# A change to a kernel

A Trainium2 kernel in raw Bass. Each change is traced through the code before it is run; then its result is given, and at the end why.

## The inputs

The reference program's inputs, by name, type and shape:

~~~text
x: float32 [1024, 512]
src: int32 [16384]
dst: int32 [16384]
L0_gnn_Wq: float32 [512, 512]
L0_gnn_bq: float32 [512]
L0_gnn_Wk: float32 [512, 512]
L0_gnn_bk: float32 [512]
L0_gnn_Wv: float32 [512, 512]
L0_gnn_bv: float32 [512]
L0_mix_W_in: float32 [512, 512]
L0_mix_b_in: float32 [512]
L0_mix_W_q: float32 [64, 4]
L0_mix_W_k: float32 [64, 4]
L0_mix_W_v: float32 [64, 64]
L0_mix_W_out: float32 [512, 512]
L0_mix_b_out: float32 [512]
L0_ffn_weight: float32 [512, 512]
L0_ffn_bias: float32 [512]
L1_gnn_Wq: float32 [2, 512, 512]
L1_gnn_bq: float32 [2, 512]
L1_gnn_Wk: float32 [2, 512, 512]
L1_gnn_Wv: float32 [2, 512, 512]
L1_gnn_Wo: float32 [2, 512, 512]
L1_gnn_bo: float32 [2, 512]
L1_gnn_W1: float32 [2, 256, 512]
L1_gnn_b1: float32 [2, 256]
L1_gnn_W2: float32 [2, 512, 256]
L1_gnn_b2: float32 [2, 512]
L1_gnn_g1: float32 [2, 512]
L1_gnn_beta1: float32 [2, 512]
L1_gnn_g2: float32 [2, 512]
L1_gnn_beta2: float32 [2, 512]
L1_gnn_ln_g: float32 [512]
L1_gnn_ln_b: float32 [512]
L1_mix_Wqkv: float32 [512, 1536]
L1_mix_Wout: float32 [512, 512]
L1_mix_bout: float32 [512]
L1_ffn_and_w1: float32 [160, 160]
L1_ffn_and_b1: float32 [160]
L1_ffn_and_w2: float32 [160, 160]
L1_ffn_and_b2: float32 [160]
L1_ffn_or_w1: float32 [160, 160]
L1_ffn_or_b1: float32 [160]
L1_ffn_or_w2: float32 [160, 160]
L1_ffn_or_b2: float32 [160]
L1_ffn_xor_w1: float32 [160, 160]
L1_ffn_xor_b1: float32 [160]
L1_ffn_xor_w2: float32 [160, 160]
L1_ffn_xor_b2: float32 [160]
~~~

## The kernel

This version passes the check below. Parts that the changes do not touch are left out, as marked.

~~~python
import numpy as np
import concourse.bass as bass
from concourse import mybir
from contextlib import ExitStack
N = 1024
D = 512
E = 16384
P = 128
TT = N // P
FC = D // P
EC = E // P
H = 8
DH = D // H
R = 4
L = 2
# ... lines 16 to 19 left out
EPS = 1e-5
NO_EDGE = -1e30
# ... lines 22 to 105 left out
        for step, i in attention_order():
# ... lines 107 to 148 left out
def build(nc, a, out):
# ... lines 150 to 154 left out
    with ctx:
        def sb(name, shape, dt=fp32):
            return ctx.enter_context(nc.sbuf_tensor(name, shape, dt))
        def sem(name):
            return ctx.enter_context(nc.semaphore(name))
        X = sb("X", [P, TT, D])
        xn_at = nc.sbuf_base
        XN = sb("XN", [P, TT, D])
        xt_at = nc.sbuf_base
        XT = sb("XT", [P, FC, N])
# ... lines 165 to 168 left out
        KR = sb("KR", [P, 2, N])
        KS0 = nc.alloc_sbuf_tensor_at("KS0", [P, 2, N], fp32r, offset=ks_at)
        ag_at = nc.sbuf_base
        AG = sb("AG", [P, FC, N])
# ... lines 173 to 178 left out
        SM = sb("SM", [P, 2, N])
# ... lines 180 to 188 left out
        st = sb("st", [P, TT, 6])
        mv = sb("mv", [P, TT, 2])
        rstd = sb("rstd", [P, TT])
# ... lines 192 to 195 left out
        bns = sb("bns", [P, 8])
# ... lines 197 to 199 left out
        ag, kr = flat(AG), flat(KR)
# ... lines 201 to 252 left out
        ucol, wcol, crow = rl[:, 8:12], bns[:, 0:4], bns[:]
# ... lines 254 to 269 left out
        zT = SM[:, 0, :]
        PTr = PT[:, 0:8192].rearrange("p (b e s n) -> p b e s n", b=2, e=2, s=TT)
        SMs = [SM[:, 0, :], SM[:, 1, :], PT[:, 8192:9216], PT[:, 9216:10240]]
        GV = XN
# ... lines 274 to 278 left out
        YS = SM[:].rearrange("p a b -> p (a b)")
# ... lines 280 to 283 left out
        W1r = nc.alloc_sbuf_tensor_at("W1r", [P, 3 * GE], fp32r, offset=qs_at + 4 * 512)
        bits = ag[:, 0:512].rearrange("p (t j n) -> p t j n", t=TT, j=4)
        m16 = ag[:, 512:544].rearrange("p (t j) -> p t j", t=TT)
        i16 = ag[:, 544:560]
        i16m = ag[:, 560:576]
        flags = ag[:, 576:608].rearrange("p (t j) -> p t j", t=TT)
        ysel = ag[:, 608:656].rearrange("p (t r k) -> p t r k", t=TT, r=2)
        pick = ag[:, 656:680].rearrange("p (t k) -> p t k", t=TT)
        res = ag[:, 688:704].rearrange("p (t r) -> p t r", t=TT)
# ... lines 293 to 298 stand in the diff
        w_loaded = [sem(f"w_loaded{s}") for s in range(WSLOTS)]
        row_loaded = [sem(f"row_loaded{s}") for s in range(2)]
        x_loaded = [sem(f"x_loaded{j}") for j in range(4)]
        idx_loaded, cols_loaded, bd_loaded, nib_loaded = (
            sem(n) for n in ("idx_loaded", "cols_loaded", "bd_loaded", "nib_loaded"))
        const_made, bd_cleared, blk_made, i16_made = (
            sem(n) for n in ("const_made", "bd_cleared", "blk_made", "i16_made"))
        pool_link, dve_link = sem("pool_link"), sem("dve_link")
        bounds_made, onehot_ready, onehot_used, mm_bounds = (
            sem(n) for n in ("bounds_made", "onehot_ready", "onehot_used", "minmax_made"))
        sums_made, bnd_made = sem("prefix_sums_made"), sem("bnd_made")
        wqn_loaded, wkn_loaded, bias_rows_loaded, wcol_made, ucol_made = (
            sem(n) for n in ("wqn_loaded", "wkn_loaded", "bias_rows_loaded", "wcol_made", "ucol_made"))
        v_loaded, mixrows_loaded, ones_row_made, x_var, x_std, x_shift_made = (
            sem(n) for n in ("v_loaded", "mixrows_loaded", "ones_row_made", "x_var", "x_std", "x_shift_made"))
        wq_rounded, m_rounded, m0_split, wv_rounded, wv_split, x0_rounded, keys_normed = (
            sem(n) for n in ("wq_rounded", "m_rounded", "m0_split", "wv_rounded", "wv_split", "x0_rounded", "keys_normed"))
        counts_floored, logs_taken, mask_made = sem("counts_floored"), sem("logs_taken"), sem("mask_made")
        negm_made, masked0, probs0 = sem("negm_made"), sem("masked0"), sem("probs0")
        rows_normed, var_ready, std_ready = sem("rows_normed"), sem("var_ready"), sem("std_ready")
        keys_max_ready, keys_exp, queries_shifted, queries_exp, queries_normed = (
            sem(n) for n in ("keys_max_ready", "keys_exp", "queries_shifted", "queries_exp", "queries_normed"))
        x2_var, x2_std, x2_shift_made = (sem(n) for n in ("x2_var", "x2_std", "x2_shift_made"))
        wstat, wsign, wmean, ffn_row = sem("w_sums"), sem("w_signs"), sem("w_mean"), sem("ffn_row_used")
        kneg, kexp, x1_biased = sem("min_ready"), sem("elu_exp"), sem("x1_biased")
        probs, recips, bn_ready, state_ready, act_chunk_ready = (
            sem(n) for n in ("probs", "recips", "bn_ready", "state_ready", "act_chunk_ready"))
        q_rounded, q_split, k_rounded, sel_made = (sem(n) for n in ("q_rounded", "q_split", "k_rounded", "sel_made"))
        v0_rounded, q0_rounded, p0_rounded = (sem(n) for n in ("v0_rounded", "q0_rounded", "p0_rounded"))
        xT_rounded, w_rounded, w_split, x_whole, ffn_made, ffn_added, z_cleared = (
            sem(n) for n in ("xT_rounded", "w_rounded", "w_split", "x_whole", "ffn_made", "ffn_added", "z_cleared"))
# ... lines 330 to 335 stand in the diff
        def evacuated(name, i):
            engine = JOBS[INDEX[(name, i)]][1]
            return {"dve": dve_evacuated, "act": act_evacuated, "dve_xT": xT_evacuated}[engine], EVAC_COUNT[(name, i)]
        def full(eng, name, i):
            eng.wait_ge(psum_full, INDEX[(name, i)] + 1)
            return slot_of(name, i)
        def done(eng, name, i):
            eng.wait_ge(*evacuated(name, i))
# ... lines 344 to 352 left out
        def row_ready(eng, name):
            n = ROWS.index(name)
            eng.wait_ge(row_loaded[n % 2], 16 * (n // 2 + 1))
# ... lines 356 to 367 left out
        for l in range(L):
            LAST_USE.update({f"gv{l}": (f"gv{l}", 3), f"gq{l}": (f"q{l}g", H - 1), f"gk{l}": (f"k{l}g", 3),
                             f"go{l}": (f"wo{l}", 3), f"w12{l}": (f"f{l}", 3)})
        block = ctx.enter_context(nc.Block())
        @block.sync
        def _(sp):
            sp.dma_start(idx_i, a["idx"]).then_inc(idx_loaded, 16)
            def load_row(n):
                sp.dma_start(BC[:, n % 2, :], a["rows"][n:n + 1, :].broadcast_to([P, D])).then_inc(row_loaded[n % 2], 16)
# ... lines 377 to 388 left out
            for j in range(4):
                sp.dma_start(X[:, 2 * j:2 * j + 2, :], x_v[:, 2 * j:2 * j + 2, :]).then_inc(x_loaded[j], 16)
            sp.dma_start(bias_rows, a["brows"].unsqueeze(0).broadcast_to([P, 2, D])).then_inc(bias_rows_loaded, 16)
# ... lines 392 to 403 left out
            sp.wait_ge(psum_full, INDEX[(f"rsum_bc{L - 1}g", H // 2 - 1)] + 1)
# ... lines 405 to 418 left out
            sp.dma_start(b2bc, a["nb2"].broadcast_to([P, 3])).then_inc(nib_loaded, 16)
            sp.wait_ge(stored, 32)
        @block.gpsimd
        def _(pool):
            links = [0]
            def link(ins):
                links[0] += 1
                ins.then_inc(pool_link, 1)
                pool.wait_ge(pool_link, links[0])
# ... lines 428 to 471 left out
            def add_ffn(j):
                xs = X[:, 2 * j:2 * j + 2, :]
                pool.wait_ge(ffn_made, j + 1)
                nc.gpsimd.tensor_tensor(xs, xs, SM[:, j % 2, :].rearrange("p (t d) -> p t d", t=2), ALU.add).then_inc(ffn_added, 1)
            def rest_of_weight(n):
                name = SPLIT_WEIGHTS[n]
                pool.wait_ge(w_rounded, n + 1)
                nc.gpsimd.tensor_tensor(WL[WSLOT[name]][:], wtile(name), ROUNDED[name][:].bitcast(fp32),
                                        ALU.subtract).then_inc(w_split, 1)
# ... lines 481 to 544 left out
        def _(act):
# ... lines 546 to 549 left out
            def take_std(n, c0=0, c1=TT):
                act.wait_ge(var_ready, n)
                nc.scalar.activation(rstd[:, c0:c1], rstd[:, c0:c1], ACT.Sqrt).then_inc(std_ready, 1)
# ... lines 553 to 562 left out
            for at, name in ((0, "mk"), (64, "mq")):
                for e in range(2):
                    dst = bd_flat[e * DH:(e + 1) * DH, at + R * e:at + R * e + 4 * 104].rearrange("p (c x) -> p c x", x=104)[:, :, 0:R]
                    act.dma_start(dst, a[name].unsqueeze(1).broadcast_to([DH, FC, R])).then_inc(bd_loaded, 16)
            for e in range(2):
                act.dma_start(bdv[e * DH:(e + 1) * DH, e * DH:(e + 1) * DH], a["mv"]).then_inc(bd_loaded, 16)
            src = full(act, "wqk", 0)
            nc.scalar.activation(wqkR[:, :, 0:96], src[:, 0:384].rearrange("p (c n) -> p c n", c=FC), ACT.Copy).then_inc(wq_rounded, 1)
            for hf in range(2):
                half = slice(hf * 4, hf * 4 + 4)
                act.wait_ge(x_var, hf + 1)
                nc.scalar.activation(rstd[:, half], rstd[:, half], ACT.Sqrt).then_inc(x_std, 1)
                act.wait_ge(x_shift_made, hf + 1)
                for t in range(hf * 4, hf * 4 + 4):
                    nc.scalar.activation(XN[:, t, :], X[:, t, :], ACT.Identity, bias=xshift[:, t:t + 1],
                                         scale=rstd[:, t:t + 1]).then_inc(rows_normed, 1)
            act.wait_ge(wcol_made, 1)
            nc.scalar.activation(wqkR[:, :, 96], wcol, ACT.Copy).then_inc(wq_rounded, 1)
            for j in range(2):
                src = full(act, "M", j)
                nc.scalar.activation(MR[:, 2 * j:2 * j + 2, :], src.rearrange("p (c n) -> p c n", c=2), ACT.Copy,
                                     scale=float(D) ** -0.5).then_inc(m_rounded, 1)
            for j in range(4):
                src = full(act, "xT0", j).rearrange("p (c n) -> p c n", c=FC)
                nc.scalar.activation(X0R[:, :, 2 * j * P:2 * (j + 1) * P], src, ACT.Copy).then_inc(x0_rounded, 1)
            copy_out(bcol, "b0", 0, lambda s: s[0:97, 0:1])
            act.wait_ge(v_loaded, 16)
            nc.scalar.activation(WVR[:], wv0, ACT.Copy).then_inc(wv_rounded, 1)
            src = full(act, "kq", 0)
            done(act, "b0", 0)
            nc.scalar.activation(kqT, src[0:97, :], ACT.Identity, bias=bcol, scale=1.0).then_inc(act_evacuated, 1)
            act.wait_ge(keys_max_ready, 1)
            nc.scalar.activation(kqT[0:32, :], kqT[0:32, :], ACT.Exp, bias=kmax, scale=1.0, accum_out=ksum).then_inc(keys_exp, 1)
            def round_query(i):
                src = full(act, "q0", i)
                act.wait_ge(ucol_made, 1)
                nc.scalar.activation(Q0R[:, i, :], src, ACT.Identity, bias=ucol[:, i:i + 1],
                                     scale=1.0).then_inc(q0_rounded, 1)
# ... lines 601 to 607 left out
            nc.scalar.activation(kx, src[0:32, 0:D], ACT.Copy, scale=krec).then_inc(act_evacuated, 1)
            copy_out(qsT[0:32, :], "qsT", 0, lambda s: s[0:32, :])
            four32 = lambda s: s[:, 0:128].rearrange("p (c n) -> p c n", c=FC)
            for t in range(TT):
                copy_out(MASK[:, t, :], "counts", t)
                for name, i in BETWEEN[t]:
# ... lines 614 to 619 left out
                    elif name == "v0":
                        src = full(act, "v0", i).rearrange("p (t d) -> p t d", t=2)
                        nc.scalar.activation(V0R[:, 2 * i:2 * i + 2, :], src, ACT.Copy).then_inc(v0_rounded, 1)
# ... lines 623 to 627 left out
            for n in range(TT + LAG0 + 1):
# ... lines 629 to 631 left out
                if n >= 1 and n - 1 < TT:
                    i = n - 1
                    act.wait_ge(masked0, i + 1)
                    nc.scalar.activation(SM[:, i % 2, :], SM[:, i % 2, :], ACT.Exp, bias=nm[:, i:i + 1], scale=-1.0,
                                         accum_out=ls[:, 0, i:i + 1]).then_inc(probs0, 1)
                i = n - LAG0
                if 0 <= i < TT:
# ... lines 639 to 641 left out
                    nc.scalar.activation(P0R[:].rearrange("p s n -> p (s n)"), src, ACT.Copy).then_inc(p0_rounded, 1)
                if n == TT:
                    act.wait_ge(wmean, 1)
                    wf = wtile("ffn")
                    nc.scalar.activation(WL[WSLOT["ffn"]][:], wf, ACT.Sign, bias=tiny[:, 2:3], scale=1.0).then_inc(wsign, 1)
# ... lines 647 to 654 left out
            def normalise_pair(j):
                pair = slice(2 * j, 2 * j + 2)
                act.wait_ge(x2_var, j + 1)
                nc.scalar.activation(rstd[:, pair], rstd[:, pair], ACT.Sqrt).then_inc(x2_std, 1)
                act.wait_ge(x2_shift_made, j + 1)
                for t in (2 * j, 2 * j + 1):
                    nc.scalar.activation(XN[:, t, :], X[:, t, :], ACT.Identity, bias=xshift[:, t:t + 1],
                                         scale=rstd[:, t:t + 1]).then_inc(rows_normed, 1)
            def elu_exp(j):
                act.wait_ge(kneg, j + 1)
                nc.scalar.activation(SM[:, j % 2, :], SM[:, j % 2, :], ACT.Exp).then_inc(kexp, 1)
# ... lines 666 to 682 left out
            for j in range(4):
                act.wait_ge(kneg, j + 5)
                nc.scalar.activation(SM[:, j % 2, :], SM[:, j % 2, :], ACT.Exp).then_inc(kexp, 1)
# ... lines 686 to 688 left out
            for j in range(2):
                src = slot_of("mixM1", j).rearrange("p (t d) -> p t d", t=2)
                nc.scalar.activation(M1R[:, 2 * j:2 * j + 2, :], src, ACT.Copy).then_inc(m1_rounded, 1)
            copy_out(GV[:, 2:4, :], "gv0", 1, lambda s: s.rearrange("p (t d) -> p t d", t=2))
            for j in range(FC):
                done(act, "zb", j)
                nc.scalar.activation(Q1R[:, j, :], QT1[:, j, :], ACT.Copy).then_inc(q1_scaled_rounded, 1)
            copy_out(GV[:, 6:8, :], "gv0", 3, lambda s: s.rearrange("p (t d) -> p t d", t=2))
            for l in range(L):
                for j in (1, 3) if l else ():
                    copy_out(GV[:, 2 * j:2 * j + 2, :], f"gv{l}", j, lambda s: s.rearrange("p (t d) -> p t d", t=2))
                def exp_unit(n):
                    act.wait_ge(*evacuated(f"score{l}g", n))
# ... lines 702 to 704 left out
                    nc.scalar.activation(SMs[n % SMB], SMs[n % SMB], ACT.Exp, bias=nm[:, n % 8:n % 8 + 1], scale=-1.0,
                                         accum_out=ls[:, pair % 2, 2 * t + e:2 * t + e + 1]).then_inc(probs, 1)
# ... lines 707 to 712 left out
                for step, n in attention_order():
                    if step == "q":
# ... lines 715 to 717 left out
                        nc.scalar.activation(QS[:, n % 2, 0, :], QF[:], ACT.Copy).then_inc(q_rounded, 1)
                    elif step == "k":
                        if n >= 2:
                            act.wait_ge(psum_full, INDEX[(f"score{l}g", 16 * n - 17)] + 1)
                        elif n == 1:
                            act.wait_ge(*pt_free)
                        src = full(act, f"k{l}g", n)
                        nc.scalar.activation(KS[n % 2][:, 0, :], src, ACT.Copy).then_inc(k_rounded, 1)
                    elif step == "score" and n >= 1:
                        exp_until(n - 1)
                    elif step == "turn":
                        exp_until(n)
                        if n % 2 == 1:
# ... lines 731 to 749 stand in the diff
                                     scale=sumc[:, 0, t:t + 1]).then_inc(out_summed, 1)
            o_v = out.rearrange("(t p) d -> p t d", p=P)
            act.wait_ge(out_summed, TT)
            act.dma_start(o_v[:, :, 112:D], X[:, :, 112:D]).then_inc(stored, 16)
            copy_out(FT[:, N:2 * N], "fT", 1)
            for i in range(1, 2 * HG, 2):
                src = full(act, "hid", i)
                nc.scalar.activation(HT[0:GU, i // 2, N:2 * N], src[0:GU, :], ACT.Relu).then_inc(act_evacuated, 1)
            copy_out(YS[:, N:2 * N], "y", 1)
            act.wait_ge(nibbles_added, 1)
            act.dma_start(o_v[:, :, 0:112], X[:, :, 0:112]).then_inc(stored, 16)
            act.wait_ge(stored, 32)
        @block.vector
        def _(dve):
            links = [0]
            def link(ins):
                links[0] += 1
                ins.then_inc(dve_link, 1)
                dve.wait_ge(dve_link, links[0])
            rounds = [0]
            def var(n_cols, first=0):
                rounds[0] += 1
                nc.vector.tensor_scalar(rstd[:, first:n_cols], mv[:, first:n_cols, 1], EPS, None, ALU.add).then_inc(var_ready, 1)
            def inverse(n_cols, first=0):
                dve.wait_ge(std_ready, rounds[0])
                link(nc.vector.reciprocal(rstd[:, first:n_cols], rstd[:, first:n_cols]))
            def std(n_cols, first=0):
                var(n_cols, first)
                inverse(n_cols, first)
            def row_stats(t, src):
                link(nc.vector.bn_stats(st[:, t, :], src))
                nc.vector.bn_aggr(mv[:, t, :], st[:, t, :]).then_inc(dve_link, 1)
                links[0] += 1
            def stats_of(sources):
                sums = {}
                for t in range(TT + 1):
                    if t < TT:
                        nc.vector.bn_stats(st[:, t, :], sources(t)).then_inc(dve_link, 1)
                        links[0] += 1
                        sums[t] = links[0]
                    if t >= 1:
                        dve.wait_ge(dve_link, sums[t - 1])
                        nc.vector.bn_aggr(mv[:, t - 1, :], st[:, t - 1, :]).then_inc(dve_link, 1)
                        links[0] += 1
            def normalise(*tiles):
                for t in tiles:
                    nc.vector.tensor_scalar(XN1[:, t, :], X[:, t, :], mv[:, t, 0:1], rstd[:, t:t + 1],
                                            ALU.subtract, ALU.mult).then_inc(rows_normed, 1)
# ... lines 798 to 801 left out
            two = lambda s: s.rearrange("p (t d) -> p t d", t=2)
            def rest_of_xT(n, j):
# ... lines 804 to 806 left out
                nc.vector.tensor_tensor(XTL[:, :, js], src, XTR[:, :, js].bitcast(fp32), ALU.subtract).then_inc(xT_evacuated, 1)
# ... lines 808 to 813 left out
            nc.vector.tensor_reduce(cmin, drow_f, AX.X, ALU.min)
            link(nc.vector.tensor_reduce(cmax, drow_f, AX.X, ALU.max))
            nc.vector.tensor_copy(cm8[:, 0:8], cmin.broadcast_to([P, 8]))
            nc.vector.tensor_copy(cm8[:, 8:16], cmax.broadcast_to([P, 8])).then_inc(mm_bounds, 1)
# ... lines 818 to 821 left out
            dve.wait_ge(*evacuated("bounds", 0))
# ... lines 823 to 833 left out
            dve.wait_ge(*evacuated("before", 0))
# ... lines 835 to 844 left out
            for hf in range(2):
# ... lines 846 to 850 left out
                nc.vector.tensor_scalar(rstd[:, half], mv[:, half, 1], EPS, None, ALU.add).then_inc(x_var, 1)
# ... lines 852 to 856 left out
            nc.vector.tensor_tensor(wqkL[:, :, 0:96], src[:, 0:384].rearrange("p (c n) -> p c n", c=FC),
                                    wqkR[:, :, 0:96].bitcast(fp32), ALU.subtract).then_inc(dve_evacuated, 1)
# ... lines 859 to 867 left out
            nc.vector.tensor_tensor(wqkL[:, :, 96], wcol, wqkR[:, :, 96].bitcast(fp32), ALU.subtract).then_inc(wcol_made, 1)
            for j in range(2):
                src = full(dve, "M", j).rearrange("p (c n) -> p c n", c=2)
                dve.wait_ge(m_rounded, j + 1)
                nc.vector.scalar_tensor_tensor(ML[:, 2 * j:2 * j + 2, :], src, float(D) ** -0.5,
                                               MR[:, 2 * j:2 * j + 2, :].bitcast(fp32), ALU.mult, ALU.subtract).then_inc(dve_evacuated, 1)
            for j in range(4):
# ... lines 875 to 877 left out
                nc.vector.tensor_tensor(X0L[:, :, js], src, X0R[:, :, js].bitcast(fp32), ALU.subtract).then_inc(dve_evacuated, 1)
            def between(name, i):
                if name == "v0":
                    src = two(full(dve, "v0", i))
                    dve.wait_ge(v0_rounded, i + 1)
                    nc.vector.tensor_tensor(V0L[:, 2 * i:2 * i + 2, :], src, V0R[:, 2 * i:2 * i + 2, :].bitcast(fp32),
                                            ALU.subtract).then_inc(dve_evacuated, 1)
                elif name == "q0":
                    src = full(dve, "q0", i)
                    dve.wait_ge(q0_rounded, i + 1)
                    nc.vector.scalar_tensor_tensor(Q0L[:, i, :], src, ucol[:, i:i + 1], Q0R[:, i, :].bitcast(fp32),
                                                   ALU.add, ALU.subtract).then_inc(dve_evacuated, 1)
# ... lines 890 to 893 left out
                elif name == "mixout":
                    src = two(full(dve, "mixout", i))
                    nc.vector.tensor_tensor(X[:, 2 * i:2 * i + 2, :], src, X[:, 2 * i:2 * i + 2, :], ALU.add).then_inc(dve_evacuated, 1)
# ... lines 897 to 904 left out
            nc.vector.tensor_tensor(WVL[:], wv0, WVR[:].bitcast(fp32), ALU.subtract).then_inc(wv_split, 1)
            done(dve, "kq", 0)
            nc.vector.tensor_reduce(kmax, kqT[0:32, :], AX.X, ALU.max, negate=True).then_inc(keys_max_ready, 1)
# ... lines 908 to 913 left out
            nc.vector.tensor_tensor(q4, l4, qm.rearrange("p (t h) -> p t h", t=TT).unsqueeze(3).broadcast_to([P, TT, H, R]),
                                    ALU.subtract).then_inc(queries_shifted, 1)
# ... lines 916 to 944 left out
            for n in range(TT + LAG0 + 1):
                if n == 6:
# ... lines 947 to 949 left out
                    nc.vector.tensor_reduce(tiny[:, 1:2], wfl, AX.X, ALU.add, apply_absolute_value=True).then_inc(wstat, 1)
# ... lines 951 to 954 left out
                if n < TT:
# ... lines 956 to 958 left out
                    else:
                        dve.wait_ge(*evacuated("adjT", 7))
                    nc.vector.scalar_tensor_tensor(SM[:, n % 2, :], src, crow[:, n:n + 1], adj0[:, n, :],
                                                   ALU.add, ALU.mult).then_inc(dve_evacuated, 1)
                    dve.wait_ge(*evacuated("score0", n))
                    dve.wait_ge(negm_made, n + 1)
                    nc.vector.tensor_tensor_reduce(out=SM[:, n % 2, :], in0=SM[:, n % 2, :], in1=negm[:, n % 2, :],
                                                   scale=-1.0, scalar=3e38, op0=ALU.add, op1=ALU.min,
                                                   accum_out=nm[:, n:n + 1]).then_inc(masked0, 1)
                i = n - LAG0
                if 0 <= i < TT:
                    src = full(dve, "turn0", i)
                    dve.wait_ge(p0_rounded, i + 1)
                    nc.vector.tensor_tensor(P0L[:].rearrange("p s n -> p (s n)"), src,
                                            P0R[:].rearrange("p s n -> p (s n)").bitcast(fp32), ALU.subtract).then_inc(dve_evacuated, 1)
# ... lines 974 to 977 left out
                if i >= 0:
# ... lines 979 to 983 left out
                    dve.wait_ge(*evacuated("attn0", i))
                    row_stats(i, X[:, i, :])
                    dve.wait_ge(dve_link, links[0])
# ... lines 987 to 999 left out
            def ffn_stats(j):
# ... lines 1001 to 1004 left out
                dve.wait_ge(dve_link, links[0])
                nc.vector.tensor_scalar(rstd[:, pair], mv[:, pair, 1], EPS, None, ALU.add).then_inc(x2_var, 1)
                dve.wait_ge(x2_std, j + 1)
                link(nc.vector.reciprocal(rstd[:, pair], rstd[:, pair]))
                nc.vector.scalar_tensor_tensor(xshift[:, pair], mv[:, pair, 0], -1.0, rstd[:, pair],
                                               ALU.mult, ALU.mult).then_inc(x2_shift_made, 1)
            def ffn_out(j):
                y = two(SM[:, j % 2, :])
                src = two(full(dve, "ffn", j))
                if j == 0:
                    dve.wait_ge(*evacuated("wsum", 0))
# ... lines 1016 to 1018 left out
                dve.wait_ge(*evacuated("ffn", j))
                link(nc.vector.tensor_scalar(y, y, -1.0, 1.0, ALU.max, ALU.min))
                link(nc.vector.tensor_scalar(y, y, 7.0, MAGIC, ALU.mult, ALU.add))
                nc.vector.tensor_scalar(y, y, MAGIC, 1.0 / 7.0, ALU.subtract, ALU.mult).then_inc(ffn_made, 1)
            def elu1(dst, name, j, n):
                src = full(dve, name, j)
                nc.vector.tensor_scalar(SM[:, n % 2, :], src, 0.0, None, ALU.min).then_inc(kneg, 1)
                dve.wait_ge(kexp, n + 1)
                nc.vector.scalar_tensor_tensor(dst, src, 0.0, SM[:, n % 2, :], ALU.max, ALU.add).then_inc(dve_evacuated, 1)
# ... lines 1028 to 1047 left out
            blk4 = blk.unsqueeze(1).broadcast_to([P, FC, P])
# ... lines 1049 to 1055 left out
            for j in range(2):
                src = two(full(dve, "mixM1", j))
                dve.wait_ge(m1_rounded, j + 1)
                nc.vector.tensor_tensor(M1L[:, 2 * j:2 * j + 2, :], src, M1R[:, 2 * j:2 * j + 2, :].bitcast(fp32),
                                        ALU.subtract).then_inc(dve_evacuated, 1)
# ... lines 1061 to 1064 left out
            copy_out(GV[:, 0:2, :], "gv0", 0, two)
            for j in range(4):
                src = full(dve, "zb", j)
                nc.vector.tensor_tensor(QT1[:, j, :], QT1[:, j, :], src, ALU.mult).then_inc(dve_evacuated, 1)
            for j in range(4):
                dve.wait_ge(q1_scaled_rounded, j + 1)
                nc.vector.tensor_tensor(Q1L[:, j, :], QT1[:, j, :], Q1R[:, j, :].bitcast(fp32), ALU.subtract).then_inc(q1_scaled_split, 1)
            copy_out(GV[:, 4:6, :], "gv0", 2, two)
            dve.wait_ge(x1_biased, TT)
# ... lines 1074 to 1080 stand in the diff
                                                   ALU.add, ALU.add).then_inc(dve_evacuated, 1)
                    done(dve, name, c)
                    nc.vector.bn_stats(st[:, 2 * c, :], XT[:, c, 0:D])
# ... lines 1084 to 1092 stand in the diff
                link(nc.vector.tensor_tensor(shift, mv[:, c0:c1, 0], scale, ALU.mult))
                nc.vector.tensor_tensor(shift, col(be)[:, c0:c1], shift, ALU.subtract).then_inc(bn_ready, 1)
# ... lines 1095 to 1101 stand in the diff
            for l in range(L):
                if l:
                    for j in (0, 2):
                        copy_out(GV[:, 2 * j:2 * j + 2, :], f"gv{l}", j, two)
                for step, n in attention_order():
                    if step == "q":
                        if n or l:
                            dve.wait_ge(q_rounded, H * l + n)
                            dve.wait_ge(q_split, H * l + n)
# ... lines 1111 to 1113 left out
                    elif step == "k":
                        src = full(dve, f"k{l}g", n)
                        dve.wait_ge(k_rounded, H // 2 * l + n + 1)
                        nc.vector.tensor_tensor(KS[n % 2][:, 1, :], src, KS[n % 2][:, 0, :].bitcast(fp32),
                                                ALU.subtract).then_inc(dve_evacuated, 1)
                    elif step == "score":
# ... lines 1120 to 1124 left out
                        nc.vector.tensor_tensor_reduce(out=SMs[n % SMB], in0=src, in1=MASK[:, unit(n)[2], :],
                                                       scale=-1.0, scalar=-0.1 * NO_EDGE, op0=ALU.add, op1=ALU.min,
                                                       accum_out=nm[:, n % 8:n % 8 + 1]).then_inc(dve_evacuated, 1)
                    elif step == "turn":
                        if n % 2 == 0:
                            turned(dve, copy_out, l, n)
                    elif step == "rsum":
# ... lines 1132 to 1137 left out
                        nc.vector.tensor_tensor(rT[32:48, :], src[0:16, 0:P], rT[0:16, :].bitcast(fp32),
                                                ALU.subtract).then_inc(dve_evacuated, 1)
                    elif step == "rsum_bc":
                        done(dve, f"agg{l}g", 4 * n + 3)
                        src = full(dve, f"rsum_bc{l}g", n)
                        nc.vector.tensor_tensor(AG[:, n, :], AG[:, n, :], src, ALU.mult).then_inc(dve_evacuated, 1)
                    if step == "turn" and n % 16 == 15:
                        dve.wait_ge(probs, UNITS * l + n + 1)
                        if n > 16 or l:
# ... lines 1147 to 1170 stand in the diff
                    if t % 2 == 0:
# ... lines 1172 to 1208 stand in the diff
            link(nc.vector.tensor_scalar(b0, m16, 0.0, None, ALU.is_lt))
            nc.vector.scalar_tensor_tensor(F6[:, :, :, 0], m16[:, :, 0:2], 16.0, b0[:, :, 0:2], ALU.add, ALU.mult)
            nc.vector.scalar_tensor_tensor(F6[:, :, :, 1], m16[:, :, 2:4], 16.0, b0[:, :, 2:4], ALU.add, ALU.mult)
            for r in range(2):
                nc.vector.tensor_copy(F6[:, :, r, 2:4], XN[:, :, 2:4])
                last = nc.vector.tensor_copy(F6[:, :, r, 4:5], XN[:, :, 1:2])
            link(last)
            f6 = F6.rearrange("p t r j -> p (t r) j")
            nc.vector.tensor_copy(Fr[:, :, 64:70], f6)
# ... lines 1218 to 1224 stand in the diff
            nc.vector.tensor_tensor(act_on.unsqueeze(2), pick[:, :, 2:3], flags[:, :, 3:4], ALU.max)
            link(nc.vector.tensor_scalar(pick[:, :, 2:3], pick[:, :, 2:3], 0.5, None, ALU.is_lt))
            link(nc.vector.tensor_tensor(act_on.unsqueeze(2), act_on.unsqueeze(2), flags[:, :, 0:1], ALU.mult))
            for i in range(0, 2 * HG, 2):
                src = full(dve, "hid", i)
                nc.vector.tensor_scalar(HT[0:GU, i // 2, 0:N], src[0:GU, :], 0.0, None, ALU.max).then_inc(dve_evacuated, 1)
            copy_out(YS[:, 0:N], "y", 0)
            ykf = yk.rearrange("p t r k -> p (t r) k")
            for j in range(2):
                src = full(dve, "yT", j)
                nc.vector.tensor_reduce(ykf[:, j * TT:(j + 1) * TT, :],
                                        src.rearrange("p (n g k) -> p n k g", n=TT, g=HG)[:, :, 0:3, :],
                                        AX.X, ALU.add).then_inc(dve_evacuated, 1)
            dve.wait_ge(nib_loaded, 16 * NIB_LOADS)
            done(dve, "yT", 1)
            link(nc.vector.tensor_tensor(ykf, ykf, b2bc.unsqueeze(1).broadcast_to([P, 2 * TT, 3]), ALU.add))
# ... lines 1241 to 1244 left out
            link(nc.vector.tensor_reduce(resf, ysel.rearrange("p t r k -> p (t r) k"), AX.X, ALU.add))
            link(nc.vector.tensor_scalar(resf, resf, 0.0, 15.0, ALU.max, ALU.min))
            link(nc.vector.tensor_scalar(resf, resf, MAGIC, MAGIC, ALU.add, ALU.subtract))
            onef = oneh.rearrange("p t r n -> p (t r) n")
            link(nc.vector.tensor_tensor(onef, resf.unsqueeze(2).broadcast_to([P, 2 * TT, 16]),
                                         i16.unsqueeze(1).broadcast_to([P, 2 * TT, 16]), ALU.is_equal))
            onet = oneh.rearrange("p t r n -> p t (r n)")
            link(nc.vector.scalar_tensor_tensor(onet, onet, 2.0, act_on.unsqueeze(2).broadcast_to([P, TT, 32]),
                                                ALU.mult, ALU.mult))
            dve.wait_ge(out_summed, TT)
            nc.vector.tensor_tensor(X[:, :, 80:112], X[:, :, 80:112], onet, ALU.add).then_inc(nibbles_added, 1)
        @block.tensor
        def _(pe):
            waited = {}
            def wait(s, v):
                if waited.get(id(s), 0) < v:
                    pe.wait_ge(s, v)
                    waited[id(s)] = v
            def begin(name, i):
                j = INDEX[(name, i)]
                if j >= 4:
                    wait(*evacuated(*JOBS[j - 4][0]))
                return slot_of(name, i)
            def need(name, *idx):
                for i in idx:
                    wait(*evacuated(name, i))
# ... lines 1271 to 1319 left out
            def split_weight(name):
                wait(w_split, SPLIT_WEIGHTS.index(name) + 1)
# ... lines 1322 to 1338 left out
            def mixer_step(name, i):
# ... lines 1340 to 1372 left out
                elif name == "kq":
                    need("wqk", 0)
                    wait(wcol_made, 2)
# ... lines 1376 to 1469 left out
            for n in range(TT + LAG0 + 1):
# ... lines 1471 to 1483 left out
                if 0 <= i < TT:
                    slot = begin("turn0", i)
                    pe.wait_ge(probs0, i + 1)
                    for s in range(TT):
                        last = turn(slot[:, s * P:(s + 1) * P], SM[:, i % 2, s * P:(s + 1) * P])
# ... lines 1489 to 1497 left out
            for name, j in AFTER_ATTN0:
                if name in ("xT1", "xT2"):
                    xT(int(name[-1]), j)
                elif name == "ffn":
                    wait(wsign, 1)
# ... lines 1503 to 1539 left out
                end(halves(slot, lambda k: selh[:, c, :], lambda k: zT, 1))
            split_token_major("gv0", *split_weight("gv0"), jobs=(2, 3))
            need("mixM1", 0, 1)
            wait(q1_scaled_split, 4)
            for j in range(4):
                slot = begin("mixout1", j)
                for hf in range(2):
                    ts = slice((2 * j + hf) * P, (2 * j + hf + 1) * P)
                    last = parts(slot[:, hf * D:(hf + 1) * D], lambda k: (Q1R[:, k, ts], Q1L[:, k, ts]),
# ... lines 1549 to 1558 stand in the diff
                        head = 2 * (g // 4) + e
                        last = mm(slot[e * DH:(e + 1) * DH, 0:2 * P], GV[:, s, head * DH:(head + 1) * DH],
                                  PTr[:, g % 2, e, s, :], s == 0, s == TT - 1)
                return last
            def both_heads(l, n):
                pair, _, t = unit(n)
                b = n // 8
                wait(q_rounded, H * l + b + 1)
                wait(q_split, H * l + b + 1)
                need(f"k{l}g", pair)
                slots = [slot_of(f"score{l}g", n + e) for e in range(2)]
                for hf in range(2):
                    hs = slice(hf * D, (hf + 1) * D)
                    for i, (qp, kp) in enumerate(((0, 0), (0, 1), (1, 0))):
                        for e in range(2):
                            own = slice(e * DH, (e + 1) * DH)
                            last = mm(slots[e][:, hs], QS[own, b % 2, qp, t % 4 * P:(t % 4 + 1) * P],
                                      KS[pair % 2][own, kp, hs], i == 0, i == 2)
# ... lines 1577 to 1585 left out
            for l in range(L):
                if l:
                    w_ready(pe, f"gv{l}")
                    token_major(f"gv{l}", wtile(f"gv{l}"), XT, ready=lambda k: state(2 * l, k))
                w_ready(pe, f"gq{l}")
                wait(x_whole, 4)
                for step, n in attention_order():
                    slot = begin(f"{step}{l}g", n)
                    if step == "q":
                        pair, hf = n // 2, n % 2
                        w = wtile(f"gq{l}")
                        for k in range(FC):
                            last = mm(slot[:, 0:D], w[:, k, pair * P:(pair + 1) * P], XT[:, k, hf * D:(hf + 1) * D],
                                      k == 0, k == FC - 1)
                        end(last)
                    elif step == "k":
# ... lines 1602 to 1604 left out
                        end(halves(slot, lambda k: w[:, k, n * P:(n + 1) * P], lambda k: XT[:, k, :], FC))
                    elif step == "score":
                        if n % 2 == 1:
                            both_heads(l, n - 1)
                    elif step == "turn":
                        wait(probs, UNITS * l + n + 1)
# ... lines 1611 to 1613 left out
                    elif step == "rsum":
                        wait(recips, H // 2 * l + n + 1)
                        end(turn(slot[0:16, 0:P], rl[:]))
                        if n == H // 2 - 1:
                            w_ready(pe, f"go{l}")
                            wo_slot = begin(f"wo{l}", 0)
                            project(wo_slot, l, (0, 1))
                    elif step == "rsum_bc":
                        need(f"rsum{l}g", n)
                        wait(sel_made, 1)
# ... lines 1624 to 1685 left out
    src, dst = g["src"].reshape(EC, P), g["dst"].reshape(EC, P)
# ... lines 1687 to 1725 left out
~~~

## The check

Each version is built for the chip and then run in the instruction-level simulator with its race detector on. The run must end, and the outputs must be finite and agree with the reference within bounds. A version can fail by a data race, a semaphore race, a deadlock, NaN or inf, wrong values, a read of memory that it has not written, or a refusal by the build. The simulator fills memory that was never written with NaN and refuses most reads of bytes that still belong to an earlier tile.

## Change 1, to the kernel above

~~~diff
--- before.py
+++ after.py
@@ -293,6 +293,8 @@
         act_on = ag[:, 704:712]
         oneh = ag[:, 768:1024].rearrange("p (t r n) -> p t r n", t=TT, r=2)
         sumc = ag[:, 1024:1040].rearrange("p (c t) -> p c t", c=2)
+        ysum, neg_mean, ysq = (ag[:, 1040 + 8 * n:1048 + 8 * n] for n in range(3))
+        squares, bit_cols = ag[:, 3072:3584], ag[:, 2560:3072].rearrange("p (t n) -> p t n", t=TT)
         yk = ag[:, 2048:2096].rearrange("p (t r k) -> p t r k", t=TT, r=2)
         psum_full, dve_evacuated, act_evacuated, xT_evacuated = (
             sem(n) for n in ("psum_full", "dve_evacuated", "act_evacuated", "xT_evacuated"))
@@ -330,6 +332,7 @@
         m1_rounded, q1_scaled_rounded, q1_scaled_split = (
             sem(n) for n in ("m1_rounded", "q1_scaled_rounded", "q1_scaled_split"))
         hid_ready, stored = sem("features_ready"), sem("stored")
+        y_summed, mean_taken, y_squared = sem("y_summed"), sem("mean_taken"), sem("y_squared")
         shift_added, out_summed, nibbles_added, hid_cleared, w1_split, sum_ready = (
             sem(n) for n in ("shift_added", "out_summed", "nibbles_added", "hid_cleared", "w1_split", "sum_coefficients_ready"))
         slot_of = lambda name, i: psum[:, INDEX[(name, i)] % 4, :]
@@ -731,19 +734,30 @@
                             turned(act, copy_out, l, n)
                     elif step == "agg":
                         copy_out(AG[:, n // 4, n % 4 * 256:(n % 4 + 1) * 256], f"agg{l}g", n, lambda s: s[:, 0:256])
-                def bn_third_chunk(n):
-                    take_std(2 * n + 3, 0, FC - 1)
+                def bn_chunk(n, c):
                     act.wait_ge(bn_ready, 2 * n + 1)
-                    nc.scalar.activation(XT[:, 2, :], XT[:, 2, :], ACT.Identity, bias=bns[:, 6:7],
-                                         scale=bns[:, 2:3]).then_inc(act_chunk_ready, 1)
-                    take_std(2 * n + 4, FC - 1, FC)
-                bn_third_chunk(2 * l)
+                    nc.scalar.activation(XT[:, c, :], XT[:, c, :], ACT.Identity, bias=bns[:, 4 + c:5 + c],
+                                         scale=bns[:, c:c + 1]).then_inc(act_chunk_ready, 1)
+                take_std(4 * l + 3, 0, FC - 1)
+                bn_chunk(2 * l, 2)
+                take_std(4 * l + 4, FC - 1, FC)
                 for c in range(2):
                     src = full(act, f"h{l}", c)
                     nc.scalar.activation(KR[:, c, :], src, ACT.Relu, bias=col(f"gb1{l}", c), scale=1.0).then_inc(act_evacuated, 1)
-                bn_third_chunk(2 * l + 1)
-            take_std(3 + 4 * L)
-            take_std(4 + 4 * L)
+                take_std(4 * l + 5, 0, FC - 1)
+                bn_chunk(2 * l + 1, 0)
+                bn_chunk(2 * l + 1, 1)
+                take_std(4 * l + 6, FC - 1, FC)
+                bn_chunk(2 * l + 1, 2)
+            take_std(3 + 4 * L, 0, TT // 2)
+            take_std(4 + 4 * L, TT // 2, TT)
+            for t in range(TT - 1):
+                act.wait_ge(y_summed, t + 1)
+                nc.scalar.activation(neg_mean[:, t:t + 1], ysum[:, t:t + 1], ACT.Copy, scale=-1.0 / D).then_inc(mean_taken, 1)
+                act.wait_ge(mean_taken, t + 1)
+                nc.scalar.activation(squares, X[:, t, :], ACT.Square, bias=neg_mean[:, t:t + 1], scale=1.0,
+                                     accum_out=ysq[:, t:t + 1]).then_inc(y_squared, 1)
+            take_std(5 + 4 * L)
             act.wait_ge(sum_ready, 1)
             for t in range(TT):
                 nc.scalar.activation(X[:, t, :], X[:, t, :], ACT.Identity, bias=sumc[:, 1, t:t + 1],
@@ -1074,7 +1088,7 @@
             for j in range(4):
                 src = two(full(dve, "mixout1", j))
                 nc.vector.tensor_tensor(X[:, 2 * j:2 * j + 2, :], src, X[:, 2 * j:2 * j + 2, :], ALU.add).then_inc(dve_evacuated, 1)
-            def branch_and_norm(name, bias, g, be):
+            def branch_and_norm(name, bias, g, be, own):
                 for c in range(FC):
                     src = full(dve, name, c)
                     nc.vector.scalar_tensor_tensor(XT[:, c, :], src, col(bias, c), XT[:, c, :],
@@ -1084,9 +1098,9 @@
                     link(nc.vector.bn_stats(st[:, 2 * c + 1, :], XT[:, c, D:N]))
                     link(nc.vector.bn_aggr(mv[:, c, :], st[:, 2 * c:2 * c + 2, :]))
                     if c == FC - 2:
-                        batchnorm(g, be, 0, FC - 1)
-                batchnorm(g, be, FC - 1, FC)
-            def batchnorm(g, be, c0, c1):
+                        batchnorm(g, be, 0, FC - 1, own)
+                batchnorm(g, be, FC - 1, FC, own)
+            def batchnorm(g, be, c0, c1, own):
                 std(c1, c0)
                 scale, shift = bns[:, c0:c1], bns[:, FC + c0:FC + c1]
                 link(nc.vector.tensor_tensor(scale, rstd[:, c0:c1], col(g)[:, c0:c1], ALU.mult))
@@ -1095,7 +1109,7 @@
                 bn_rounds[0] += 1
                 dve.wait_ge(bn_ready, bn_rounds[0])
                 for c in range(c0, c1):
-                    if c != FC - 2:
+                    if c in own:
                         nc.vector.tensor_scalar(XT[:, c, :], XT[:, c, :], bns[:, c:c + 1], bns[:, 4 + c:5 + c],
                                                 ALU.mult, ALU.add).then_inc(state_ready, 1)
             bn_rounds = [0]
@@ -1147,24 +1161,32 @@
                             dve.wait_ge(psum_full, INDEX[(f"rsum{l}g", n // 16 - 1) if n > 16 else ("rsum0g", H // 2 - 1)] + 1)
                         link(nc.vector.tensor_scalar(rl[:], ls[:, n // 16 % 2, :], 1e-16, None, ALU.add))
                         nc.vector.reciprocal(rl[:], rl[:]).then_inc(recips, 1)
-                branch_and_norm(f"wo{l}", f"gbo{l}", f"g1{l}", f"be1{l}")
-                dve.wait_ge(act_chunk_ready, 2 * l + 1)
-                branch_and_norm(f"f{l}", f"gb2{l}", f"g2{l}", f"be2{l}")
-            stats_of(lambda t: two(full(dve, "gT", t // 2) if t % 2 == 0 else slot_of("gT", t // 2))[:, t % 2, :])
-            dve.wait_ge(dve_link, links[0])
-            std(TT)
-            row_ready(dve, "L1_gnn_ln_g")
-            dve.wait_ge(shift_added, TT)
+                branch_and_norm(f"wo{l}", f"gbo{l}", f"g1{l}", f"be1{l}", (0, 1, 3))
+                dve.wait_ge(act_chunk_ready, 4 * l + 1)
+                branch_and_norm(f"f{l}", f"gb2{l}", f"g2{l}", f"be2{l}", (3,))
             made = {}
             def step(key, ins):
                 ins.then_inc(dve_link, 1)
                 links[0] += 1
                 made[key] = links[0]
-            for n in range(TT + 3):
+            for t in range(TT + 1):
+                if t < TT:
+                    src = full(dve, "gT", t // 2) if t % 2 == 0 else slot_of("gT", t // 2)
+                    step(("stats", t), nc.vector.bn_stats(st[:, t, :], two(src)[:, t % 2, :]))
+                if t >= 1:
+                    dve.wait_ge(dve_link, made["stats", t - 1])
+                    step(("moments", t - 1), nc.vector.bn_aggr(mv[:, t - 1, :], st[:, t - 1, :]))
+                if t == TT // 2 + 1:
+                    dve.wait_ge(dve_link, made["moments", TT // 2 - 1])
+                    var(TT // 2)
+            dve.wait_ge(dve_link, made["moments", TT - 1])
+            var(TT, TT // 2)
+            row_ready(dve, "L1_gnn_ln_g")
+            for n in range(TT + 1):
                 t = n
                 if t < TT:
                     if t >= 2:
-                        dve.wait_ge(dve_link, made["sum", t - 2])
+                        dve.wait_ge(y_summed, t - 1)
                     src = two(slot_of("gT", t // 2))[:, t % 2, :]
                     ins = nc.vector.scalar_tensor_tensor(SM[:, t % 2, 0:D], src, mv[:, t, 0:1], row("L1_gnn_ln_g"),
                                                          ALU.subtract, ALU.mult)
@@ -1172,37 +1194,43 @@
                         step(("scaled", t), ins)
                     else:
                         ins.then_inc(dve_evacuated, 1)
+                if n == 0:
+                    continue
+                if n == 1:
+                    inverse(TT)
+                    dve.wait_ge(shift_added, TT)
                 t = n - 1
-                if 0 <= t < TT:
-                    if t % 2 == 0:
-                        dve.wait_ge(dve_link, made["scaled", t])
-                    else:
-                        dve.wait_ge(*evacuated("gT", t // 2))
-                    step(("sum", t), nc.vector.scalar_tensor_tensor(X[:, t, :], SM[:, t % 2, 0:D], rstd[:, t:t + 1],
-                                                                     X[:, t, :], ALU.mult, ALU.add))
-                t = n - 2
-                if 0 <= t < TT:
-                    dve.wait_ge(dve_link, made["sum", t])
-                    step(("stats", t), nc.vector.bn_stats(st[:, t, :], X[:, t, :]))
-                t = n - 3
-                if 0 <= t < TT:
-                    dve.wait_ge(dve_link, made["stats", t])
-                    step(("moments", t), nc.vector.bn_aggr(mv[:, t, :], st[:, t, :]))
-            dve.wait_ge(dve_link, links[0])
-            std(TT)
-            for t in range(TT):
-                last = nc.vector.tensor_scalar(XN[:, t, 0:80], X[:, t, 0:80], mv[:, t, 0:1], rstd[:, t:t + 1],
-                                               ALU.subtract, ALU.mult)
-            link(last)
+                if t % 2 == 0:
+                    dve.wait_ge(dve_link, made["scaled", t])
+                else:
+                    dve.wait_ge(*evacuated("gT", t // 2))
+                if t < TT - 1:
+                    nc.vector.scalar_tensor_tensor(X[:, t, :], SM[:, t % 2, 0:D], rstd[:, t:t + 1], X[:, t, :], ALU.mult, ALU.add,
+                                                   accum_out=ysum[:, t:t + 1]).then_inc(y_summed, 1)
+                else:
+                    nc.vector.scalar_tensor_tensor(X[:, t, :], SM[:, t % 2, 0:D], rstd[:, t:t + 1], X[:, t, :],
+                                                   ALU.mult, ALU.add).then_inc(y_summed, 1)
+            dve.wait_ge(y_summed, TT)
+            link(nc.vector.bn_stats(st[:, TT - 1, :], X[:, TT - 1, :]))
+            link(nc.vector.bn_aggr(mv[:, TT - 1, :], st[:, TT - 1, :]))
+            nc.vector.tensor_scalar(neg_mean[:, TT - 1:TT], mv[:, TT - 1, 0:1], -1.0, None, ALU.mult)
+            nc.vector.tensor_scalar(rstd[:, TT - 1:TT], mv[:, TT - 1, 1:2], EPS, None, ALU.add)
+            dve.wait_ge(y_squared, TT - 1)
+            nc.vector.tensor_scalar(rstd[:, 0:TT - 1], ysq[:, 0:TT - 1], 1.0 / D, EPS, ALU.mult, ALU.add).then_inc(var_ready, 1)
+            rounds[0] += 1
+            step("centred", nc.vector.tensor_tensor(XN[:, :, 0:80], X[:, :, 0:80],
+                                                    neg_mean.unsqueeze(2).broadcast_to([P, TT, 80]), ALU.add))
+            inverse(TT)
             nc.vector.tensor_scalar(sumc[:, 0, :], rstd[:], 1.0, None, ALU.add)
-            nc.vector.scalar_tensor_tensor(sumc[:, 1, :], mv[:, :, 0], -1.0, rstd[:], ALU.mult, ALU.mult).then_inc(sum_ready, 1)
+            nc.vector.tensor_tensor(sumc[:, 1, :], neg_mean, rstd[:], ALU.mult).then_inc(sum_ready, 1)
+            link(nc.vector.tensor_tensor(bit_cols, XN[:, :, 16:80], rstd[:].unsqueeze(2).broadcast_to([P, TT, 64]), ALU.mult))
             dve.wait_ge(i16_made, 2)
             dve.wait_ge(hid_cleared, 1)
-            nc.vector.tensor_scalar(flags[:, :, 0:1], XN[:, :, 0:1], 0.5, None, ALU.is_ge)
-            nc.vector.tensor_scalar(flags[:, :, 1:4], XN[:, :, 1:4], 0.5, None, ALU.is_gt)
-            link(nc.vector.tensor_scalar(bits, XN[:, :, 16:80].rearrange("p t (j n) -> p t j n", j=4), 0.5, None, ALU.is_gt))
             bf = bits.rearrange("p t j n -> p (t j) n")
-            link(nc.vector.tensor_tensor(bf, bf, i16m.unsqueeze(1).broadcast_to([P, TT * 4, 16]), ALU.mult))
+            link(nc.vector.scalar_tensor_tensor(bf, bit_cols.rearrange("p t (j n) -> p (t j) n", j=4), 0.5,
+                                                i16m.unsqueeze(1).broadcast_to([P, TT * 4, 16]), ALU.is_gt, ALU.mult))
+            step("flag_cols", nc.vector.tensor_tensor(XN[:, :, 0:4], XN[:, :, 0:4],
+                                                      rstd[:].unsqueeze(2).broadcast_to([P, TT, 4]), ALU.mult))
             mf = m16.rearrange("p t j -> p (t j)")
             link(nc.vector.tensor_reduce(mf, bf, AX.X, ALU.min))
             b0 = bits[:, :, 0, 0:4]
@@ -1218,7 +1246,10 @@
             link(nc.vector.tensor_copy(Fr[:, :, 0:6], f6))
             nc.vector.tensor_tensor(Fr[:, :, 32:38], f6, Fr[:, :, 0:6].bitcast(fp32), ALU.subtract)
             nc.vector.tensor_tensor(Fr[:, :, 96:102], f6, Fr[:, :, 0:6].bitcast(fp32), ALU.subtract).then_inc(hid_ready, 1)
+            nc.vector.tensor_scalar(flags[:, :, 0:1], XN[:, :, 0:1], 0.5, None, ALU.is_ge)
+            nc.vector.tensor_scalar(flags[:, :, 1:4], XN[:, :, 1:4], 0.5, None, ALU.is_gt)
             copy_out(FT[:, 0:N], "fT", 0)
+            dve.wait_ge(*evacuated("fT", 0))
             nc.vector.tensor_copy(pick[:, :, 0:1], flags[:, :, 1:2])
             nc.vector.scalar_tensor_tensor(pick[:, :, 1:2], flags[:, :, 1:2], 0.5, flags[:, :, 2:3], ALU.is_lt, ALU.mult)
             link(nc.vector.tensor_tensor(pick[:, :, 2:3], flags[:, :, 1:2], flags[:, :, 2:3], ALU.max))
@@ -1549,10 +1580,15 @@
                                  lambda k: (M1R[:, k, :], M1L[:, k, :]), FC)
                 end(last)
             def state(n, c):
-                if c == FC - 2:
-                    wait(act_chunk_ready, n)
+                l, after_ffn = (n - 1) // 2, n % 2 == 0
+                if after_ffn and c < FC - 1:
+                    wait(act_chunk_ready, 4 * l + 2 + c)
+                elif after_ffn:
+                    wait(state_ready, 4 * l + 4)
+                elif c == FC - 2:
+                    wait(act_chunk_ready, 4 * l + 1)
                 else:
-                    wait(state_ready, 3 * n - 2 + min(c, 2))
+                    wait(state_ready, 4 * l + 1 + min(c, 2))
             def aggregate(slot, l, g):
                 for s in range(TT):
                     for e in range(2):
~~~

### Trace

1. The hunks, in order.
- New views of `ag`: `ysum`, `neg_mean`, `ysq` at columns 1040 to 1063, `bit_cols` at 2560:3072, `squares` at 3072:3584.
- New semaphores `y_summed`, `mean_taken`, `y_squared`.
- ACT: `bn_third_chunk` becomes `bn_chunk(n, c)`, with chunks 0, 1, 2 after the FFN. The final square roots become two halves, then seven mean/square pairs, then `take_std(5 + 4 * L)`.
- DVE: `branch_and_norm` and `batchnorm` take `own`, (0,1,3) then (3,). `act_chunk_ready` is awaited at 4l+1.
- DVE tail: gT statistics are inlined, the sum emits `ysum`, tile 7 keeps bn_stats, and `XN` is centred and then scaled. `bits`, `flags` and `sumc` are computed differently, and a wait on `evacuated("fT", 0)` is added.
- PE: `state` has new thresholds.

2. Do the `state` thresholds match? Per layer, DVE increments `state_ready` three times after wo (chunks 0, 1, 3) and once after f (chunk 3), four in all. For n=2l+1, `4 * l + 1 + min(c, 2)` gives 4l+1, 4l+2, 4l+3 for c=0, 1, 3. For n=2l+2, chunk 3 needs 4l+4. ACT increments `act_chunk_ready` once after wo (4l+1), then for c=0, 1, 2 (4l+2 to 4l+4), which is `4 * l + 2 + c`. With n=4, l=(4-1)//2=1 and the thresholds are 6, 7, 8. The counts agree.

3. Is `bns` safe with three ACT chunks? `bn_chunk(2l+1, 0)` waits `bn_ready >= 4l+3`, the increment that follows columns 0:3 and 4:7. The next batchnorm round writes columns 3 and 7 only. Layer 1's wo round rewrites 0:3 after `full(dve, "wo1", c)`. PE reached wo1 only after gv1, which called `state(2, k)` and so waited on all ACT chunks. That PE wait also orders DVE's new access of `XT`. In the wo-to-f step, `dve.wait_ge(act_chunk_ready, 4 * l + 1)` covers chunk 2.

4. Can the square-root rounds deadlock? ACT takes 4l+3, chunk 2, 4l+4, relu, 4l+5, chunks 0 and 1, 4l+6, chunk 2. When DVE waits for round 4l+6 it has already raised `bn_ready` to 4l+3, so ACT's chunks 0 and 1 are not blocked. With L=2 the tail uses rounds 11, 12 and 13. `var(4)` is 11, `var(8, 4)` is 12, and the hand-written `rounds[0] += 1` is 13. ACT's `take_std` arguments are 11, 12, 13. No cycle arises.

5. The gT statistics. Trip t=0 issues stats 0; t=1 issues stats 1, waits for stats 0 and issues moments 0. At t=5, after moments 4, the wait on `made["moments", 3]` precedes `var(4)`, which reads `mv[:, 0:4]`. At t=8 moments 7 is issued, and it is awaited before `var(8, 4)`. ACT's root on columns 0:4 is disjoint from DVE's write of 4:8. `inverse(TT)` waits for `std_ready >= 12`, so it sees both halves.

6. The scale/sum loop. n=0 scales tile 0. n=1 scales tile 1, runs the linked reciprocal, waits `shift_added` and sums tile 0. n=2 waits `y_summed >= 1` before reusing SM slot 0. n=7 waits 6, meaning sum 5, before writing slot 1. n=8 sums tile 7. Even tiles wait on `made["scaled", t]` and odd ones on the gT evacuation. The removed `std` wait returns as `inverse` before the first use of `rstd`, and `shift_added` still precedes the first use of `X`.

7. The ACT square loop. For t=0, `y_summed >= 1` covers `ysum` and `X[:, 0, :]`, and `mean_taken >= 1` covers its own `neg_mean[:, 0:1]`. For t=6 the values are 7 and 7. Is rewriting `squares` ordered? The Trainium skill's ScalarE and TensorE pages describe ACT as strict FIFO. Between square t and square t+1 stands a wait on the later Copy's `mean_taken`, so the earlier square is behind it. The last trip raises `y_squared` to 7, as DVE asks. The square's `scale=1.0, bias=neg_mean` gives centred squares, and dividing by D gives the variance. The values are right.

8. The DVE block after the loop. `dve.wait_ge(y_summed, TT)` covers `X[:, 7, :]`. The bn_stats and bn_aggr for tile 7 are linked. Then:
`nc.vector.tensor_scalar(neg_mean[:, TT - 1:TT], mv[:, TT - 1, 0:1], -1.0, None, ALU.mult)` has no increment.
`nc.vector.tensor_scalar(rstd[:, TT - 1:TT], ...)` has no increment either.
`dve.wait_ge(y_squared, TT - 1)` waits only for ACT.
The `rstd[:, 0:TT - 1]` operation raises `var_ready`.
`step("centred", ... neg_mean.unsqueeze(2).broadcast_to([P, TT, 80]) ...)` reads all eight columns of `neg_mean`.

9. Is column 7 of `neg_mean` ordered before that read? Columns 0 to 6 come from ACT and are covered by `y_squared >= 7`. Column 7 is DVE's own write. ACT's `y_squared` depends on `y_summed` values 1 to 7, all raised before the write to column 7, so that wait says nothing about it. The last `link` is on bn_aggr, before the write. `var_ready` is raised by a later instruction, but DVE consumes its answer only in `inverse(TT)`, which stands after the centred subtraction. No wait lies between this write and this read.

10. Could queue order close it? The Trainium skill's VectorE page says that the drain does not make a same-engine read-after-write safe, and that AWS's compiler treats one as needing a semaphore. It also records that one intervening DVE op removed the stale read on silicon, and two stand here. That is a measured timing effect, not a completion edge for a race detector. The surrounding code does not lean on it: `bn_aggr` of t-1 waits for its statistics although stats t stands between. The pair therefore stays unordered.

11. The other unlinked write, `rstd[:, 7]`, is closed. The later `var_ready` increment follows it in the strict FIFO, ACT waits for that, and `inverse` waits for ACT. `sumc[:, 1, :]` reads `neg_mean` after the linked reciprocal, so it is ordered too.

12. Remaining places. `bit_cols` is linked before `bits` reads it. `flag_cols` follows that read and is covered by the next `link`. The moved `flags` writes are followed by the fT copy and `evacuated("fT", 0)` before `pick` reads them. `bit_cols` viewed as [P, 32, 16] matches `bits`. ACT rewrites `X` only after `sum_ready`, behind the centred read. PE's reads of `AG` for wo1 end before gT is full. Whether `Fr`, `HT` or a Pool clear shares `ag` columns 1040 to 1063 or 2560 to 3583 lies in left-out lines.

13. Weighing. Counts, rounds and values hold, and no hang appears. One fault is on the printed lines: the centred subtraction reads `neg_mean[:, 7]` written by DVE with no semaphore between. It is present on every schedule, so the race detector should report it first. The remaining doubt is whether the detector accepts DVE queue order across two intervening instructions.

Verdict before the run: it fails with a data race (chance of passing: 17 in 100).

### Result

The version failed with a data race.

~~~text
RaceCondition: Single-core race (core 0)
READ(AG) without proper synchronization with prior op WRITE(AG) which is DVE instruction #1095, but this READ is only synchronized with DVE instructions through #1094.
Prior Instruction I-3807 : DVE TensorScalarPtr wait:S[dve_link]>=187 out=[dt.float32@AG_set+1055:[[4096, 128], [1, 1]]] in=[dt.float32@mv_set+14:[[16, 128], [1, 1]], -1] op0=AluOpType.mult reverse0=False op1=AluOpType.bypass reverse1=False apply_transpose=False is_tensor_scalar_addr=False is_scalar_tensor_tensor=False is_tensor_tensor_scan=False negate_second_output=False 
Current Instruction I-3811 : DVE TensorTensor out=[dt.float32@XN_set:[[4096, 128], [512, 8], [1, 80]]] in=[dt.float32@X_set:[[4096, 128], [512, 8], [1, 80]], dt.float32@AG_set+1048:[[4096, 128], [1, 8], [0, 80]]] op=AluOpType.add  update:S[dve_link]++1
~~~

## Trying a fix

Step 9 found it. `AG_set+1055` is column 7 of `neg_mean` (1048 + 7), written by I-3807, DVE instruction #1095, and read by I-3811, whose DVE knowledge ends at #1094. The repair must give that write its own `dve_link` increment and a wait before the centred subtraction.

~~~diff
--- before.py
+++ after.py
@@ -1214,5 +1214,5 @@
             link(nc.vector.bn_stats(st[:, TT - 1, :], X[:, TT - 1, :]))
             link(nc.vector.bn_aggr(mv[:, TT - 1, :], st[:, TT - 1, :]))
-            nc.vector.tensor_scalar(neg_mean[:, TT - 1:TT], mv[:, TT - 1, 0:1], -1.0, None, ALU.mult)
+            link(nc.vector.tensor_scalar(neg_mean[:, TT - 1:TT], mv[:, TT - 1, 0:1], -1.0, None, ALU.mult))
             nc.vector.tensor_scalar(rstd[:, TT - 1:TT], mv[:, TT - 1, 1:2], EPS, None, ALU.add)
             dve.wait_ge(y_squared, TT - 1)
~~~

`link` raises `dve_link` on the column 7 write and waits for the new total, so the broadcast read is ordered. Later totals come from `links[0]`, so no count shifts, and the wait depends on DVE alone, so it adds no cycle. The write of `rstd[:, 7]` stays covered through `var_ready` and `std_ready`. The remaining risk is a hidden second fault, such as `bit_cols` overlapping a view in left-out lines or a rounded flag value. Chance of passing: 85 in 100.

The patched version passed the check.

The run confirms that ordering the column 7 write ends the reported race and that no second fault shows; the patched version was not run on a chip. The patch cures the fault. "must give that write its own `dve_link` increment" is too strong: one on the following `rstd` write, awaited before the read, also covers it. "no count shifts" is false: later `dve_link` totals rise by one.

## Why change 1 failed

The deciding rule is the race detector's: a same-engine read-after-write on VectorE needs a wait that covers the write, or an explicit drain, between the two; the automatic drain after each op, as the Trainium skill's VectorE page says, does not make it safe. Before the change the tail read `mv` and `rstd` directly, behind the wait on `links[0]` and the round trip of `std(TT)`. The same page measured that one intervening DVE op also removes the stale read, and two stand here. Harm on a chip is therefore unproven: a measurement is no guarantee for these shapes (not run).

The trace in hindsight. The forecast of a data race was right, and step 9 decided it. Step 7 is loose in one citation: "ScalarE and TensorE pages describe ACT as strict FIFO". That description stands on the TensorE page. Step 9's closing sentence, "No wait lies between this write and this read", is false as worded: `dve.wait_ge(y_squared, TT - 1)` stands between them. As the same step says, that wait does not cover the write of column 7. Step 12's claim that "PE's reads of `AG` for wo1 end before gT is full" rests on left-out lines, and its doubt about `Fr`, `HT` or a Pool clear was left open. The patched version keeps those views and the square loop, so the check accepts them.

To carry over. When a column of a shared vector gets its own writer on the same VectorE queue, check that a completion wait or an explicit drain stands between that write and the first read of the whole vector; a wait on another engine's signal counts only where that signal is itself ordered after the completion of the write or of a later compute instruction or drain in the same queue.
